# A change to a kernel

A Trainium2 kernel in raw Bass. Each change is traced through the code before it is run; then its result is given, and at the end why.

## The inputs

The reference program's inputs, by name, type and shape:

~~~text
x: float32 [4, 128, 128, 128]
L0_conv_ln0_g: float32 [128]
L0_conv_ln0_b: float32 [128]
L0_conv_ln1_g: float32 [128]
L0_conv_ln1_b: float32 [128]
L0_conv_ln2_g: float32 [128]
L0_conv_ln2_b: float32 [128]
L0_conv_W_out: float32 [128, 128]
L0_conv_W_whiten: float32 [128, 128]
L0_conv_W_key: float32 [512, 128]
L0_conv_W_recep: float32 [128, 128]
L0_conv_W_value: float32 [128, 512]
L0_ffn_router_w: float32 [128, 8]
L0_ffn_router_b: float32 [8]
L0_ffn_expert_w: float32 [8, 128, 128]
L0_ffn_expert_b: float32 [8, 128]
~~~

## The kernel

This version passes the check below.

~~~python
from contextlib import ExitStack
import concourse.bass as bass
from concourse import mybir
P = 128
TILES = 4
TOKENS = TILES * P
SLOTS = 2
UNROLL = 4
ACT = mybir.ActivationFunctionType
ALU = mybir.AluOpType
F32 = mybir.dt.float32
F32R = mybir.dt.float32r
U32 = mybir.dt.uint32
EPS_CHANNEL = 1e-6
EPS = 1e-5
DEPTH = 7
FIRST_LOOPED = 9
X, T0, T1, X1 = range(4)
Z3_TURN, Z2_TURN = 0, 1
SCALAR_TILE = 1
BLOCK = 32
PAIRS = 3
TANH_BLOCK = 1
def metaformer_layer(
    nc: bass.Bass,
    x: bass.AP,
    ln0_g: bass.AP,
    ln0_b: bass.AP,
    ln1_g: bass.AP,
    ln1_b: bass.AP,
    ln2_g: bass.AP,
    ln2_b: bass.AP,
    w_out_t: bass.AP,
    w_whiten: bass.AP,
    w_key_t: bass.AP,
    w_recep_t: bass.AP,
    w_value_t: bass.AP,
    router_w: bass.AP,
    router_b: bass.AP,
    expert_w: bass.AP,
    expert_b: bass.AP,
    identity: bass.AP,
    out: bass.AP,
):
    B, C, H, W = x.shape
    HID = w_key_t.shape[1]
    HB = HID // P
    E = router_w.shape[1]
    HALF = E // 2
    PER_IMAGE = H * W // TOKENS
    GROUPS = B * PER_IMAGE
    CHUNKS = 2 * TILES
    VECTOR_TILES = [t for t in range(TILES) if t != SCALAR_TILE]
    VECTORS = TILES - 1
    QUADS = P // BLOCK
    assert C == P and H * W % TOKENS == 0 and HALF * P == TOKENS and HB == 4 and E == 8
    ROUNDS = (GROUPS - 3 - FIRST_LOOPED) // UNROLL
    last_looped = FIRST_LOOPED + ROUNDS * UNROLL
    swapped = {GROUPS - 3: GROUPS - 2, GROUPS - 2: GROUPS - 3}
    x_groups = x.rearrange("b c h w -> b c (h w)").rearrange("b c (n t) -> c b n t", t=TOKENS)
    out_groups = out.rearrange("b c h w -> b c (h w)").rearrange("b c (n t) -> c b n t", t=TOKENS)
    with ExitStack() as ctx:
        def sb(name, shape, dt=F32):
            return ctx.enter_context(nc.sbuf_tensor(name, shape, dt))
        def sem(name):
            return ctx.enter_context(nc.semaphore(name))
        psum = ctx.enter_context(nc.psum_tensor("psum", [P, 8 * TOKENS], F32))
        bank = [psum[:, i * TOKENS:(i + 1) * TOKENS] for i in range(8)]
        turn_a, att, value, turn_b = bank[0], bank[1], bank[2], bank[7]
        hidden = [bank[3], bank[4], bank[5], bank[6]]
        expert_means, rout_means = (bank[2], bank[6]), bank[7][:, 0:router_w.shape[1]]
        expert_pairs = [psum[:, i * TOKENS:(i + 2) * TOKENS] for i in (3, 5, 1)]
        def tiled(t):
            return t[:].rearrange("p (t c) -> p t c", t=TILES)
        ident = sb("ident", [P, P])
        over_c = sb("over_c", [P, P])
        less_over_c = sb("less_over_c", [P, P])
        minus_half = sb("minus_half", [P, 3, TILES])
        eps_rows = sb("eps_rows", [P, 4, TILES])
        expert_ids = sb("expert_ids", [P, 2, E])
        g0_row = sb("g0_row", [P, C])
        b0_row = sb("b0_row", [P, C])
        cols = sb("cols", [P, 5])
        g1_col, b1_col, g2_col, b2_col, b2_less_g2 = (cols[:, i:i + 1] for i in range(5))
        wout = sb("wout", [P, C])
        wvalue = sb("wvalue", [P, HB, C])
        mix_hi = sb("mix_hi", [P, HID], F32R)
        mix_lo = sb("mix_lo", [P, HID], F32R)
        exp_hi = sb("exp_hi", [P, E * C], F32R)
        exp_lo = sb("exp_lo", [P, E * C], F32R)
        rout_parts = sb("rout_parts", [P, 2, BLOCK], F32R)
        whiten = sb("whiten", [P, C])
        keyrecep = sb("keyrecep", [P, HID + C])
        raw_exp = sb("raw_exp", [P, E * C])
        raw_rout = sb("raw_rout", [P, E])
        exp_bias = sb("exp_bias", [1, E * C])
        rout_bias = sb("rout_bias", [1, E])
        merged = sb("merged", [P, HID + C])
        scaled = sb("scaled", [P, HID + C])
        full = sb("full", [P, HID + C])
        full_exp = sb("full_exp", [P, E * C])
        full_rout = sb("full_rout", [P, E])
        x_in = sb("x_in", [P, SLOTS, TOKENS])
        x_tok = sb("x_tok", [P, UNROLL, TILES, C])
        bn = sb("bn", [P, 4, TILES // 2, 6])
        var_eps = sb("var_eps", [P, 4, TILES])
        neg_mean = sb("neg_mean", [P, 4, TILES])
        rstd = sb("rstd", [P, 4, TILES])
        shift = sb("shift", [P, 4, TILES])
        centred = sb("centred", [P, TILES, C])
        t0 = sb("t0", [P, SLOTS, TILES, C])
        z1 = sb("z1", [P, TILES, C])
        silu = sb("silu", [P, TOKENS])
        t1 = sb("t1", [P, UNROLL, TILES, C])
        z2 = sb("z2", [P, TILES, C])
        z2_full = sb("z2_full", [P, TOKENS])
        z2_hi = sb("z2_hi", [P, TOKENS], F32R)
        z2_lo = sb("z2_lo", [P, TOKENS], F32R)
        relu = sb("relu", [P, HB, TOKENS])
        squared = sb("squared", [P, HB, TOKENS])
        gate_tanh = sb("gate_tanh", [P, TOKENS])
        gated_kv = sb("gated_kv", [P, TOKENS])
        x1 = sb("x1", [P, UNROLL, TILES, C])
        z3 = sb("z3", [P, TILES, C])
        z3_hi = sb("z3_hi", [P, TOKENS], F32R)
        z3_lo = sb("z3_lo", [P, TOKENS], F32R)
        logits = sb("logits", [P, TILES, BLOCK])
        top_logit = sb("top_logit", [P, TILES, 8])
        top_index = sb("top_index", [P, TILES, 8], U32)
        top_id = sb("top_id", [P, TILES, 2])
        logit_gap = sb("logit_gap", [P, TILES])
        gap_tanh = sb("gap_tanh", [P, TILES])
        top_prob = sb("top_prob", [P, TILES, 2])
        one_hot = sb("one_hot", [P, TILES, 2, E])
        gates = sb("gates", [P, TILES, E])
        weighted = sb("weighted", [P, UNROLL, E, TOKENS])
        paced = sb("paced", [P, 3, UNROLL])
        y_out = sb("y_out", [P, SLOTS, TOKENS])
        ident_loaded, rows_loaded, mix_loaded, experts_loaded = (
            sem(n) for n in ("ident_loaded", "rows_loaded", "mix_loaded", "experts_loaded"))
        fills_ready, constants_ready = sem("fills_ready"), sem("constants_ready")
        merged_done, mix_means_done, expert_means_done = (
            sem(n) for n in ("merged_done", "mix_means_done", "expert_means_done"))
        rows_doubled, b2_less_g2_ready, merged_ready, scaled_ready = (
            sem(n) for n in ("rows_doubled", "b2_less_g2_ready", "merged_ready", "scaled_ready"))
        full_ready, weights_hi_ready, weights_split = (sem(n) for n in ("full_ready", "weights_hi_ready", "weights_split"))
        x_loaded = [sem(f"x_loaded{i}") for i in range(SLOTS)]
        y_stored = [sem(f"y_stored{i}") for i in range(SLOTS)]
        z1_turned, z2_turned, z3_turned = (sem(n) for n in ("z1_turned", "z2_turned", "z3_turned"))
        att_done, recep_done, value_done, router_done = (
            sem(n) for n in ("att_done", "recep_done", "value_done", "router_done"))
        last_y_turned, last_y_ready = sem("last_y_turned"), sem("last_y_ready")
        key_done = sem("key_done")
        experts_done = sem("experts_done")
        x_tok_ready, z1_ready, silu_ready, z2_ready, z2_hi_ready = (
            sem(n) for n in ("x_tok_ready", "z1_ready", "silu_ready", "z2_ready", "z2_hi_ready"))
        z2_full_ready = sem("z2_full_ready")
        relu_ready, squared_ready = sem("relu_ready"), sem("squared_ready")
        gate_ready, z3_ready, z3_hi_ready, gap_tanh_ready, y_ready = (
            sem(n) for n in ("gate_ready", "z3_ready", "z3_hi_ready", "gap_tanh_ready", "y_ready"))
        weighted_scalar_ready = sem("weighted_scalar_ready")
        bn_ready, var_eps_ready = sem("bn_ready"), sem("var_eps_ready")
        bn_x1_ready, var_x1_ready = sem("bn_x1_ready"), sem("var_x1_ready")
        centred_ready, t0_ready, t1_ready, z2_lo_ready = (
            sem(n) for n in ("centred_ready", "t0_ready", "t1_ready", "z2_lo_ready"))
        gated_kv_ready, x1_ready, z3_lo_ready = (sem(n) for n in ("gated_kv_ready", "x1_ready", "z3_lo_ready"))
        logits_ready = sem("logits_ready")
        top_logit_ready, top_index_ready, logit_gap_ready, top_id_ready, top_prob_ready, one_hot_ready, one_hot_weighted, gates_ready = (
            sem(n) for n in ("top_logit_ready", "top_index_ready", "logit_gap_ready", "top_id_ready", "top_prob_ready",
                             "one_hot_ready", "one_hot_weighted", "gates_ready"))
        weighted_ready = sem("weighted_ready")
        rstd_t_ready, shift_t_ready = sem("rstd_t_ready"), sem("shift_t_ready")
        rstd_x1_ready, shift_x1_ready = sem("rstd_x1_ready"), sem("shift_x1_ready")
        carried_ready = sem("carried_ready")
        halves_added, quarters_added, experts_added = (
            sem(n) for n in ("halves_added", "quarters_added", "experts_added"))
        y_sum_ready = sem("y_sum_ready")
        def y_group(place):
            return swapped.get(place, place) if isinstance(place, int) else place
        def direct(g):
            return isinstance(g, int) and g >= GROUPS - 2
        def count(g, per=1, extra=0):
            return (g + 1) * per + extra
        def live(g):
            return 0 <= g < GROUPS if isinstance(g, int) else True
        def wait_for(eng, semaphore, g, per=1, extra=0):
            if live(g):
                eng.wait_ge(semaphore, count(g, per, extra))
        def wait_first(eng, *choices):
            for semaphore, g, per, extra in choices:
                if live(g):
                    eng.wait_ge(semaphore, count(g, per, extra))
                    return
        def wait_weighted(eng, g, t):
            if t == SCALAR_TILE:
                eng.wait_ge(weighted_scalar_ready, count(g))
            else:
                eng.wait_ge(weighted_ready, count(g - 1, VECTORS, VECTOR_TILES.index(t) + 1))
        def quad(t, i):
            return t[i * BLOCK:(i + 1) * BLOCK, :].rearrange("r (j n) -> r j n", j=QUADS)
        def quad_of(groups, g, i):
            image = groups[:, g // PER_IMAGE, g % PER_IMAGE, :]
            return image[:, i * P:(i + 1) * P].rearrange("(j r) n -> r j n", r=BLOCK)
        def block_order(t):
            return t.rearrange("p (j t a) -> p t j a", j=QUADS, t=TILES)
        def tokens_of(t, j):
            return t[:].rearrange("c (t j r) -> c j t r", t=TILES, j=QUADS)[:, j]
        def lasts(place):
            return sum(direct(y_group(i)) for i in range(place + 1))
        def y_count(place):
            return place + 1 - lasts(place) if isinstance(place, int) else count(place)
        def statistics_rows(s):
            rows = [row for row, g in ((X, s + 1), (T0, s), (T1, s - 1)) if live(g)]
            return (rows[0], rows[-1] + 1) if rows else None
        def run_steps(eng, step, prepare={}):
            for s in range(FIRST_LOOPED):
                if s in prepare:
                    prepare[s]()
                step(s, s % UNROLL)
            with nc.Fori(0, ROUNDS, engines=(eng.engine,), hint_back_edge=True, head_slot={eng.engine: 0}) as turn:
                for i in range(UNROLL):
                    step(turn * UNROLL + FIRST_LOOPED + i, (FIRST_LOOPED + i) % UNROLL)
            for s in range(last_looped, GROUPS + DEPTH):
                step(s, s % UNROLL)
        block = ctx.enter_context(nc.Block())
        @block.sync
        def _(sp):
            def load(dst, source, loaded):
                sp.dma_start(dst, source).then_inc(loaded, 16)
            def load_x(g, k):
                wait_for(sp, x_tok_ready, g - 2)
                for i in range(QUADS):
                    sp.dma_start(quad(x_in[:, k, :], i), quad_of(x_groups, g, i)).then_inc(x_loaded[k], 16)
            load(ident[:], identity, ident_loaded)
            load_x(0, 0)
            load(g0_row[:], ln0_g.unsqueeze(0).to_broadcast([P, C]), rows_loaded)
            load(b0_row[:], ln0_b.unsqueeze(0).to_broadcast([P, C]), rows_loaded)
            load(wout[:], w_out_t, rows_loaded)
            load_x(1, 1)
            for i, column in enumerate((ln1_g, ln1_b, ln2_g, ln2_b)):
                load(cols[:, i:i + 1], column.unsqueeze(1), mix_loaded)
            load(whiten[:], w_whiten, mix_loaded)
            load(keyrecep[:, 0:HID], w_key_t, mix_loaded)
            load(keyrecep[:, HID:], w_recep_t, mix_loaded)
            load(raw_exp[:].rearrange("p (e c) -> p e c", e=E), expert_w.rearrange("e d c -> d e c"), experts_loaded)
            load(raw_rout[:], router_w, experts_loaded)
            load(exp_bias[:], expert_b.rearrange("e c -> (e c)").unsqueeze(0), experts_loaded)
            load(rout_bias[:], router_b.unsqueeze(0), experts_loaded)
            load(wvalue[:], w_value_t.rearrange("(j p) c -> p j c", p=P), experts_loaded)
            def step(s, q):
                k = q % SLOTS
                if live(s + 3):
                    load_x(s + 3, 1 - k)
                place = s - 7
                if live(place):
                    g = y_group(place)
                    if direct(g):
                        sp.wait_ge(last_y_ready, lasts(place))
                        for i in range(QUADS):
                            rows = slice(i * BLOCK, (i + 1) * BLOCK)
                            sp.dma_start(out_groups[rows, g // PER_IMAGE, g % PER_IMAGE, :], y_out[rows, 1 - k, :]).then_inc(y_stored[1 - k], 16)
                    else:
                        sp.wait_ge(y_ready, y_count(place))
                        for i in range(QUADS):
                            sp.dma_start(quad_of(out_groups, g, i), quad(y_out[:, 1 - k, :], i)).then_inc(y_stored[1 - k], 16)
            load_x(2, 0)
            run_steps(sp, step)
            for k in range(SLOTS):
                sp.wait_ge(y_stored[k], 64 * ((GROUPS + 1 - k) // 2))
        @block.tensor
        def _(pe):
            def split_product(dst, lhs_hi, lhs_lo, rhs_hi, rhs_lo):
                pe.matmul(dst, lhs_hi, rhs_hi, start=True, stop=False)
                pe.matmul(dst, lhs_hi, rhs_lo, start=False, stop=False)
                return pe.matmul(dst, lhs_lo, rhs_hi, start=False, stop=True)
            def prepare_experts():
                pe.wait_ge(experts_loaded, 16 * EXPERT_LOADS)
                pe.wait_ge(t1_ready, 1)
                for h, means in enumerate(expert_means):
                    part = slice(h * TOKENS, (h + 1) * TOKENS)
                    pe.matmul(means[:], less_over_c[:], raw_exp[:, part], start=True, stop=False)
                    pe.matmul(means[:], over_c[0:1, :], exp_bias[:, part], start=False, stop=True)
                pe.matmul(rout_means, less_over_c[:], raw_rout[:], start=True, stop=False)
                pe.matmul(rout_means, over_c[0:1, :], rout_bias[:], start=False, stop=True).then_inc(expert_means_done, 1)
            def prepare_mix():
                pe.wait_ge(mix_loaded, 16 * MIX_LOADS)
                pe.wait_ge(fills_ready, 1)
                pe.matmul(bank[3][:], whiten[:], keyrecep[:, 0:HID], start=True, stop=True)
                pe.matmul(bank[4][:, 0:C], whiten[:], keyrecep[:, HID:], start=True, stop=True).then_inc(merged_done, 1)
                prepare_experts()
                pe.wait_ge(scaled_ready, 1)
                pe.matmul(bank[5][:], over_c[:], scaled[:, 0:HID], start=True, stop=True)
                pe.matmul(bank[0][:, 0:C], over_c[:], scaled[:, HID:], start=True, stop=True).then_inc(mix_means_done, 1)
                pe.wait_ge(weights_split, 1)
                pe.wait_ge(full_ready, 2)
            def await_experts():
                pe.wait_ge(weights_split, 2)
            def turn(dst, src_tile, done):
                for i in range(TILES):
                    last = pe.transpose(dst[:, i * P:(i + 1) * P], src_tile(i), ident[:])
                last.then_inc(done, 1)
            def turn_sum(dst, slot, done):
                for e in range(E + 1):
                    for i in range(TILES):
                        tok = slice(i * P, (i + 1) * P)
                        last = pe.matmul(dst[:, tok], weighted[:, slot, e, tok] if e < E else x1[:, slot, i, :], ident[:],
                                         is_transpose=True, start=(e == 0 and i == 0), stop=(e == E), skip_group_check=True)
                last.then_inc(done, 1)
            def step(s, q):
                k = q % SLOTS
                g = s - 3
                if live(g):
                    wait_for(pe, squared_ready, g, HB)
                    if live(s - 5):
                        wait_weighted(pe, s - 5, 2)
                    else:
                        wait_for(pe, gated_kv_ready, s - 4)
                for t in range(TILES):
                    g = s - 3
                    if live(g):
                        for j in range(HB):
                            last = pe.matmul(value[:, t * C:(t + 1) * C], squared[:, j, t * P:(t + 1) * P], wvalue[:, j, :],
                                             start=(j == 0), stop=(j == HB - 1))
                        if t == TILES - 1:
                            last.then_inc(value_done, 1)
                    g = s - 4
                    if t == Z3_TURN and live(g):
                        wait_for(pe, z3_ready, g)
                        wait_for(pe, silu_ready, s - 2)
                        turn(turn_b, lambda t: z3[:, t, :], z3_turned)
                    g = s - 2
                    if t == Z2_TURN and live(g):
                        wait_for(pe, z2_ready, g)
                        wait_for(pe, gate_ready, s - 3)
                        turn(turn_a, lambda t: z2[:, t, :], z2_turned)
                g = s - 4
                if live(g):
                    wait_for(pe, z3_lo_ready, g)
                    if live(s - 5):
                        wait_weighted(pe, s - 5, 3)
                    else:
                        wait_for(pe, relu_ready, s - 3, HB)
                    for n, (part, moving) in enumerate(((0, z3_hi), (1, z3_hi), (0, z3_lo))):
                        for j in range(QUADS):
                            last = pe.matmul(hidden[1][j * BLOCK:(j + 1) * BLOCK, 0:P], rout_parts[:, part, :].bitcast(F32), tokens_of(moving, j).bitcast(F32),
                                             start=(n == 0), stop=(n == 2), tile_position=(0, j * BLOCK))
                    last.then_inc(router_done, 1)
                g = s - 1
                if live(g):
                    wait_for(pe, z1_ready, g)
                    wait_first(pe, (z3_lo_ready, s - 4, 1, 0), (silu_ready, s - 2, 1, 0))
                    turn(turn_b, lambda t: z1[:, t, :], z1_turned)
                wait_for(pe, z2_lo_ready, s - 2)
                for j in range(HB):
                    g = s - 2
                    if live(g):
                        if j == 1:
                            wait_first(pe, (logits_ready, s - 4, 1, 0), (relu_ready, s - 3, HB, 0))
                        elif live(s - 5):
                            wait_weighted(pe, s - 5, 3 if j == 0 else 1)
                        else:
                            wait_for(pe, relu_ready, s - 3, HB)
                        cut = slice(j * P, (j + 1) * P)
                        split_product(hidden[j][:], mix_hi[:, cut], mix_lo[:, cut], z2_hi[:], z2_lo[:]).then_inc(key_done, 1)
                g = s - 1
                if live(g):
                    wait_for(pe, silu_ready, g)
                    if isinstance(g, int) and g == 0:
                        pe.wait_ge(rows_doubled, 1)
                    if live(s - 5):
                        wait_weighted(pe, s - 5, 2)
                    else:
                        wait_for(pe, t1_ready, s - 2)
                    for t in range(TILES):
                        last = pe.matmul(att[:, t * C:(t + 1) * C], silu[:, t * P:(t + 1) * P], wout[:], start=True, stop=True)
                    last.then_inc(att_done, 1)
                g = s - 2
                if live(g):
                    wait_for(pe, z2_full_ready, g)
                    for t in range(TILES):
                        tok = slice(t * P, (t + 1) * P)
                        last = pe.matmul(turn_a[:, t * C:(t + 1) * C], z2_full[:, tok], full[:, HID:], start=True, stop=True)
                    last.then_inc(recep_done, 1)
                place = s - 7
                g = y_group(place)
                if live(place) and direct(g):
                    wait_weighted(pe, g, SCALAR_TILE)
                    wait_weighted(pe, g, TILES - 1)
                    pe.wait_ge(z3_lo_ready, count(GROUPS - 1))
                    if lasts(place) > 1:
                        pe.wait_ge(last_y_ready, lasts(place) - 1)
                    turn_sum(turn_b, g % UNROLL, last_y_turned)
                g = s - 4
                if live(g):
                    for c in range(CHUNKS):
                        t, h = divmod(c, 2)
                        if c == 1:
                            wait_first(pe, (relu_ready, s - 2, HB, c + 1 - HB), (logits_ready, g, 1, 0))
                        elif c < HB:
                            if live(s - 2):
                                wait_for(pe, relu_ready, s - 2, HB, c + 1 - HB)
                            elif c == 0:
                                wait_weighted(pe, g - 1, 3)
                            else:
                                wait_weighted(pe, g - 1, 1)
                        elif c == 4:
                            if live(s - 1):
                                wait_for(pe, t1_ready, s - 1)
                            else:
                                wait_weighted(pe, g - 1, 2)
                        elif c == 5:
                            if live(s - 3):
                                wait_for(pe, gated_kv_ready, s - 3)
                            else:
                                wait_weighted(pe, g - 1, 2)
                        elif c >= 2 * PAIRS:
                            wait_weighted(pe, g, t - PAIRS)
                        tok, cut = slice(t * P, (t + 1) * P), slice(h * TOKENS, (h + 1) * TOKENS)
                        split_product(expert_pairs[t % PAIRS][:, cut], z3_hi[:, tok], z3_lo[:, tok], exp_hi[:, cut], exp_lo[:, cut]
                                      ).then_inc(experts_done, 1)
            pe.wait_ge(ident_loaded, 16)
            run_steps(pe, step, {2: prepare_mix, 4: await_experts})
        @block.scalar
        def _(act):
            def normalise(dst, src, row, ready):
                for t in range(TILES):
                    last = act.activation(dst[:, t, :], src[:, t, :], ACT.Identity,
                                          bias=shift[:, row, t:t + 1], scale=rstd[:, row, t:t + 1])
                last.then_inc(ready, 1)
            def step(s, q):
                k = q % SLOTS
                g = s - 4
                if live(g):
                    wait_for(act, z3_turned, g)
                    wait_for(act, experts_done, g - 1, CHUNKS)
                    act.activation(z3_hi[:], turn_b[:], ACT.Identity, bias=1.0).then_inc(z3_hi_ready, 1)
                g = s - 2
                if live(g):
                    wait_for(act, z2_turned, g)
                    wait_for(act, recep_done, g - 1)
                    act.activation(z2_hi[:], turn_a[:], ACT.Identity, bias=1.0).then_inc(z2_hi_ready, 1)
                g = s - 1
                if live(g):
                    act.wait_ge(shift_t_ready, count(g))
                    wait_for(act, z1_turned, g - 1)
                    normalise(z1, t0[:, 1 - k], T0, z1_ready)
                g = s - 2
                if live(g):
                    wait_for(act, z2_lo_ready, g)
                    act.activation(z2_full[:], turn_a[:], ACT.Identity, bias=1.0).then_inc(z2_full_ready, 1)
                g = s - 1
                if live(g):
                    wait_for(act, z1_turned, g)
                    wait_for(act, att_done, g - 1)
                    act.activation(silu[:], turn_b[:], ACT.Silu, bias=b1_col, scale=g1_col).then_inc(silu_ready, 1)
                for j in range(HB + 1):
                    g = s - 2
                    if live(g):
                        if j < HB:
                            act.wait_ge(key_done, count(g - 1, HB, j + 1))
                            act.activation(relu[:, j, :], hidden[j][:], ACT.Relu).then_inc(relu_ready, 1)
                        if j == 1:
                            wait_for(act, value_done, g - 1)
                        if j > 0:
                            act.wait_ge(relu_ready, count(g - 1, HB, j))
                            act.activation(squared[:, j - 1, :], relu[:, j - 1, :], ACT.Square).then_inc(squared_ready, 1)
                    g = s - 4
                    if j == TANH_BLOCK and live(g):
                        wait_for(act, logit_gap_ready, g)
                        act.activation(gap_tanh[:], logit_gap[:], ACT.Tanh, scale=0.5).then_inc(gap_tanh_ready, 1)
                g = s - 2
                if live(g):
                    wait_for(act, recep_done, g)
                    wait_for(act, gated_kv_ready, g - 1)
                    act.activation(gate_tanh[:], turn_a[:], ACT.Tanh, scale=0.5).then_inc(gate_ready, 1)
                place = s - 7
                if live(place) and direct(y_group(place)):
                    act.wait_ge(last_y_turned, lasts(place))
                    act.wait_ge(y_stored[1 - k], load_count(place - 2, 1 - k))
                    act.activation(y_out[:, 1 - k, :].rearrange("c (i t a) -> c t i a", i=QUADS, t=TILES),
                                   turn_b[:].rearrange("c (t i a) -> c t i a", i=QUADS, t=TILES), ACT.Copy).then_inc(last_y_ready, 1)
                g = s - 3
                if live(g):
                    act.wait_ge(shift_x1_ready, count(g))
                    wait_for(act, z3_turned, g - 1)
                    normalise(z3, x1[:, (q - 3) % UNROLL], X1, z3_ready)
                g = s - 4
                if live(g):
                    wait_for(act, gates_ready, g)
                    wait_for(act, y_ready, g - UNROLL)
                    t = SCALAR_TILE
                    act.wait_ge(experts_done, count(g - 1, CHUNKS, 2 * t + 2))
                    for e in range(E):
                        last = act.activation(weighted[:, q, e, t * C:(t + 1) * C], expert_pairs[t % PAIRS][:, e * C:(e + 1) * C], ACT.Copy,
                                              scale=gates[:, t, e:e + 1])
                    last.then_inc(weighted_scalar_ready, 1)
                g = s - 1
                if live(g):
                    act.wait_ge(shift_t_ready, count(s))
                    wait_for(act, z2_turned, g - 1)
                    normalise(z2, t1[:, (q - 1) % UNROLL], T1, z2_ready)
            act.wait_ge(mix_loaded, 16 * MIX_LOADS)
            run_steps(act, step)
        @block.vector
        def _(dve):
            def prepare_rows():
                dve.wait_ge(rows_loaded, 16 * ROW_LOADS)
                dve.tensor_scalar(g0_row[:], g0_row[:], 2.0 * (1.0 + EPS) ** -0.5, None, ALU.mult)
                dve.tensor_scalar(b0_row[:], b0_row[:], 2.0, None, ALU.mult)
                dve.tensor_scalar(wout[:], wout[:], 2.0, None, ALU.mult).then_inc(rows_doubled, 1)
                dve.wait_ge(rows_doubled, 1)
                dve.wait_ge(constants_ready, 1)
            def prepare_mix():
                dve.wait_ge(mix_loaded, 16 * MIX_LOADS)
                dve.tensor_tensor(b2_less_g2, b2_col, g2_col, ALU.subtract).then_inc(b2_less_g2_ready, 1)
                dve.wait_ge(merged_done, 1)
                dve.tensor_copy(merged[:, 0:HID], bank[3][:])
                dve.tensor_copy(merged[:, HID:], bank[4][:, 0:C]).then_inc(merged_ready, 1)
                dve.wait_ge(b2_less_g2_ready, 1)
                dve.wait_ge(merged_ready, 1)
                dve.tensor_scalar(scaled[:], merged[:], b2_less_g2, None, ALU.mult).then_inc(scaled_ready, 1)
                dve.wait_ge(mix_means_done, 1)
                dve.scalar_tensor_tensor(full[:, 0:HID], merged[:, 0:HID], g2_col, bank[5][:], ALU.mult, ALU.add)
                dve.scalar_tensor_tensor(full[:, HID:HID + C], merged[:, HID:], g2_col, bank[0][:, 0:C], ALU.mult, ALU.add
                                         ).then_inc(full_ready, 1)
                dve.wait_ge(full_ready, 1)
                dve.tensor_copy(mix_hi[:], full[:, 0:HID]).then_inc(weights_hi_ready, 1)
                dve.wait_ge(weights_hi_ready, 1)
                dve.tensor_tensor(mix_lo[:], full[:, 0:HID], mix_hi[:].bitcast(F32), ALU.subtract).then_inc(weights_split, 1)
                dve.wait_ge(expert_means_done, 1)
                for h, means in enumerate(expert_means):
                    part = slice(h * TOKENS, (h + 1) * TOKENS)
                    dve.tensor_tensor(full_exp[:, part], means[:], raw_exp[:, part], ALU.add)
                dve.tensor_tensor(full_rout[:], rout_means, raw_rout[:], ALU.add).then_inc(full_ready, 1)
            def prepare_experts():
                dve.wait_ge(full_ready, 2)
                dve.wait_ge(weights_split, 1)
                dve.tensor_copy(exp_hi[:], full_exp[:])
                dve.tensor_copy(rout_parts[:, 0, 0:E], full_rout[:]).then_inc(weights_hi_ready, 1)
                dve.wait_ge(weights_hi_ready, 2)
                dve.tensor_tensor(exp_lo[:], full_exp[:], exp_hi[:].bitcast(F32), ALU.subtract)
                dve.tensor_tensor(rout_parts[:, 1, 0:E], full_rout[:], rout_parts[:, 0, 0:E].bitcast(F32), ALU.subtract
                                  ).then_inc(weights_split, 1)
            def pair_statistics(src, row, pairs=range(TILES // 2)):
                for i in pairs:
                    last = dve.bn_stats(bn[:, row, i, :], src[:, 2 * i:2 * i + 2, :].rearrange("p j c -> p c j"))
                return last
            moments = bn[:].rearrange("p r i (j f) -> p r (i j) f", j=2)
            def moments_to_rows(rows, done):
                dve.tensor_scalar(neg_mean[:, rows], moments[:, rows, :, 1], -1.0, None, ALU.mult)
                dve.scalar_tensor_tensor(var_eps[:, rows], moments[:, rows, :, 2], 1.0 / C, eps_rows[:, rows], ALU.mult, ALU.add
                                         ).then_inc(done, 1)
            def turn_x(g, q, k):
                dve.wait_ge(x_loaded[k], load_count(g, k))
                wait_for(dve, carried_ready, g - UNROLL, 16)
                dve.transpose(x_tok[:, q].rearrange("p t (j r) -> p t j r", r=BLOCK), block_order(x_in[:, k, :])).then_inc(x_tok_ready, 1)
            def make_centred(g, q):
                dve.wait_ge(rstd_t_ready, count(g))
                for t in range(TILES):
                    last = dve.scalar_tensor_tensor(centred[:, t, :], x_tok[:, q, t, :], neg_mean[:, X, t:t + 1], g0_row[:],
                                                    ALU.add, ALU.mult)
                last.then_inc(centred_ready, 1)
            def prepare_first():
                turn_x(0, 0, 0)
                prepare_rows()
                dve.wait_ge(x_tok_ready, 1)
                pair_statistics(x_tok[:, 0], X).then_inc(bn_ready, 1)
                dve.wait_ge(bn_ready, 1)
                moments_to_rows(slice(X, X + 1), var_eps_ready)
                turn_x(1, 1, 1)
                make_centred(0, 0)
                dve.wait_ge(x_tok_ready, 2)
                pair_statistics(x_tok[:, 1], X)
            def step(s, q):
                k = q % SLOTS
                if live(s):
                    dve.wait_ge(centred_ready, count(s))
                    for t in range(TILES):
                        last = dve.scalar_tensor_tensor(t0[:, k, t, :], centred[:, t, :], rstd[:, X, t:t + 1], b0_row[:],
                                                        ALU.mult, ALU.add)
                    last.then_inc(t0_ready, 1)
                if live(s - 4):
                    wait_for(dve, z3_hi_ready, s - 4)
                    dve.scalar_tensor_tensor(z3_lo[:], turn_b[:], 1.0, z3_hi[:].bitcast(F32), ALU.add, ALU.subtract
                                             ).then_inc(z3_lo_ready, 1)
                if live(s - 2):
                    wait_for(dve, z2_hi_ready, s - 2)
                    dve.scalar_tensor_tensor(z2_lo[:], turn_a[:], 1.0, z2_hi[:].bitcast(F32), ALU.add, ALU.subtract
                                             ).then_inc(z2_lo_ready, 1)
                if live(s - 3):
                    wait_for(dve, value_done, s - 3)
                    if not live(s - 2):
                        wait_for(dve, gate_ready, s - 3)
                    dve.scalar_tensor_tensor(gated_kv[:], gate_tanh[:], 1.0, value[:], ALU.add, ALU.mult
                                             ).then_inc(gated_kv_ready, 1)
                if live(s - 4):
                    wait_for(dve, router_done, s - 4)
                    dve.transpose(logits[:].rearrange("p t e -> p (t e)"), hidden[1][:, 0:P]).then_inc(logits_ready, 1)
                if live(s - 3):
                    dve.wait_ge(gated_kv_ready, count(s - 3))
                    wait_for(dve, carried_ready, s - 3, 16)
                    wait_for(dve, y_sum_ready, s - 7, 16)
                    dve.tensor_tensor(x1[:, (q - 3) % UNROLL], tiled(gated_kv), t1[:, (q - 3) % UNROLL], ALU.add).then_inc(x1_ready, 1)
                wait_for(dve, logits_ready, s - 4)
                if live(s):
                    dve.wait_ge(t0_ready, count(s))
                    last_bn = pair_statistics(t0[:, k], T0)
                if live(s - 4):
                    for t in range(TILES):
                        last = dve.max(top_logit[:, t, :], logits[:, t, 0:E])
                    last.then_inc(top_logit_ready, 1)
                if live(s - 3):
                    dve.wait_ge(x1_ready, count(s - 3))
                    pair_statistics(x1[:, (q - 3) % UNROLL], X1, range(1))
                if live(s - 4):
                    dve.wait_ge(top_logit_ready, count(s - 4))
                    dve.tensor_tensor(logit_gap[:], top_logit[:, :, 1], top_logit[:, :, 0], ALU.subtract).then_inc(logit_gap_ready, 1)
                if live(s - 3):
                    pair_statistics(x1[:, (q - 3) % UNROLL], X1, range(1, TILES // 2)).then_inc(bn_x1_ready, 1)
                if live(s - 4):
                    for t in range(TILES):
                        last = dve.max_index(top_index[:, t, :], top_logit[:, t, :], logits[:, t, 0:E])
                    last.then_inc(top_index_ready, 1)
                if live(s - 3):
                    dve.wait_ge(bn_x1_ready, count(s - 3))
                    wait_for(dve, shift_x1_ready, s - 4)
                    moments_to_rows(slice(X1, X1 + 1), var_x1_ready)
                if live(s - 4):
                    dve.wait_ge(top_index_ready, count(s - 4))
                    dve.tensor_copy(top_id[:], top_index[:, :, 0:2]).then_inc(top_id_ready, 1)
                    wait_for(dve, gap_tanh_ready, s - 4)
                    dve.tensor_scalar(top_prob[:, :, 0], gap_tanh[:], -0.5, 0.5, ALU.mult, ALU.add)
                    dve.tensor_scalar(top_prob[:, :, 1], gap_tanh[:], 0.5, 0.5, ALU.mult, ALU.add).then_inc(top_prob_ready, 1)
                    dve.wait_ge(top_id_ready, count(s - 4))
                    for j in range(2):
                        last = dve.tensor_tensor(one_hot[:, :, j, :], expert_ids[:, 0:1, :].to_broadcast([P, TILES, E]),
                                                 top_id[:, :, j:j + 1].to_broadcast([P, TILES, E]), ALU.is_equal)
                    last.then_inc(one_hot_ready, 1)
                if live(s - 1):
                    wait_for(dve, att_done, s - 1)
                    dve.tensor_tensor(t1[:, (q - 1) % UNROLL], tiled(att), t0[:, 1 - k], ALU.add).then_inc(t1_ready, 1)
                if live(s - 4):
                    dve.wait_ge(top_prob_ready, count(s - 4))
                    dve.wait_ge(one_hot_ready, count(s - 4))
                    dve.tensor_tensor(one_hot[:], one_hot[:], top_prob[:].unsqueeze(3).to_broadcast([P, TILES, 2, E]), ALU.mult
                                      ).then_inc(one_hot_weighted, 1)
                if live(s - 1):
                    dve.wait_ge(t1_ready, count(s - 1))
                    last_bn = pair_statistics(t1[:, (q - 1) % UNROLL], T1)
                rows = statistics_rows(s)
                if rows:
                    last_bn.then_inc(bn_ready, 1)
                if live(s - 4):
                    dve.wait_ge(one_hot_weighted, count(s - 4))
                    dve.tensor_tensor(gates[:], one_hot[:, :, 0, :], one_hot[:, :, 1, :], ALU.add).then_inc(gates_ready, 1)
                if rows:
                    dve.wait_ge(bn_ready, count(s + 1))
                    if not isinstance(s, int) or s > 0:
                        dve.wait_ge(shift_t_ready, count(s - 1))
                    moments_to_rows(slice(*rows), var_eps_ready)
                def weigh(t):
                    dve.wait_ge(experts_done, count(s - 5, CHUNKS, 2 * t + 2))
                    dve.tensor_tensor(weighted[:, q, :, t * C:(t + 1) * C], expert_pairs[t % PAIRS].rearrange("p (e c) -> p e c", e=E),
                                      gates[:, t, :].unsqueeze(2).to_broadcast([P, E, C]), ALU.mult).then_inc(weighted_ready, 1)
                place = s - 7
                if live(place) and not direct(y_group(place)):
                    g = y_group(place)
                    slot = g % UNROLL if isinstance(g, int) else (q - 7) % UNROLL
                    wait_for(dve, y_sum_ready, g, 16)
                    if live(place - 2):
                        dve.wait_ge(y_stored[1 - k], load_count(place - 2, 1 - k))
                    dve.transpose(block_order(y_out[:, 1 - k, :]), weighted[:, slot, 0].rearrange("p (t j r) -> p t j r", t=TILES, r=BLOCK)
                                  ).then_inc(y_ready, 1)
                if live(s - 4):
                    dve.wait_ge(gates_ready, count(s - 4))
                    weigh(0)
                if live(s + 2):
                    turn_x(s + 2, (q + 2) % UNROLL, k)
                    dve.wait_ge(x_tok_ready, count(s + 2))
                    pair_statistics(x_tok[:, (q + 2) % UNROLL], X)
                if live(s - 4):
                    weigh(2)
                    weigh(3)
                if live(s + 1):
                    make_centred(s + 1, (q + 1) % UNROLL)
            run_steps(dve, step, {0: prepare_first, 2: prepare_mix, 3: prepare_experts})
        @block.gpsimd
        def _(pool):
            pool.memset(over_c[:], 1.0 / C)
            pool.memset(less_over_c[:], -1.0 / C).then_inc(fills_ready, 1)
            for e in range(E):
                pool.memset(expert_ids[:, :, e:e + 1], float(e))
            for row, eps in ((X, EPS * EPS_CHANNEL / (1.0 + EPS)), (T1, 4 * EPS), (T0, 4 * EPS), (X1, EPS)):
                pool.memset(eps_rows[:, row, :], eps)
            pool.memset(rout_parts[:].bitcast(F32), 0.0)
            pool.memset(minus_half[:], -0.5).then_inc(constants_ready, 1)
            pool.wait_ge(constants_ready, 1)
            def step(s, q):
                k = q % SLOTS
                def add_halves(slot, n, done):
                    pool.dma_start(weighted[:, slot, 0:n].rearrange("p e t -> p (e t)"),
                                   weighted[:, slot, n:2 * n].rearrange("p e t -> p (e t)"), accum_op=ALU.add).then_inc(done, 16)
                def add_tokens(dst, src, done):
                    pool.dma_start(dst, src, accum_op=ALU.add).then_inc(done, 16)
                if live(s - 5) and not direct(s - 5):
                    wait_weighted(pool, s - 5, SCALAR_TILE)
                    wait_weighted(pool, s - 5, TILES - 1)
                    pool.tensor_tensor(paced[:, 0, q:q + 1], minus_half[:, 0, 0:1], minus_half[:, 0, 0:1], ALU.add)
                    add_halves((q - 5) % UNROLL, 4, halves_added)
                if live(s - 2):
                    wait_for(pool, z2_ready, s - 2)
                    if live(s + 1):
                        wait_for(pool, x_tok_ready, s + 1)
                    else:
                        wait_for(pool, carried_ready, s - 3, 16)
                if not direct(s - 6):
                    wait_for(pool, quarters_added, s - 6, 16)
                if live(s - 2) or live(s - 6):
                    pool.tensor_tensor(paced[:, 1, q:q + 1], minus_half[:, 0, 0:1], minus_half[:, 0, 0:1], ALU.add)
                if live(s - 2):
                    slot = (q - 2) % UNROLL
                    add_tokens(t1[:, slot].rearrange("p t c -> p (t c)"), x_tok[:, slot].rearrange("p t c -> p (t c)"), carried_ready)
                if live(s - 6) and not direct(s - 6):
                    add_halves((q - 6) % UNROLL, 1, experts_added)
                if live(s - 3):
                    wait_for(pool, var_x1_ready, s - 3)
                    wait_for(pool, z3_ready, s - 4)
                    pool.tensor_tensor(rstd[:, X1], var_eps[:, X1], minus_half[:, 0], ALU.pow).then_inc(rstd_x1_ready, 1)
                    wait_for(pool, rstd_x1_ready, s - 3)
                    pool.tensor_tensor(shift[:, X1], neg_mean[:, X1], rstd[:, X1], ALU.mult).then_inc(shift_x1_ready, 1)
                if live(s - 6) and not direct(s - 6):
                    wait_for(pool, experts_added, s - 6, 16)
                    wait_for(pool, y_sum_ready, s - 7, 16)
                    pool.tensor_tensor(paced[:, 2, q:q + 1], minus_half[:, 0, 0:1], minus_half[:, 0, 0:1], ALU.add)
                    slot = (q - 6) % UNROLL
                    add_tokens(weighted[:, slot, 0], x1[:, slot].rearrange("p t c -> p (t c)"), y_sum_ready)
                if statistics_rows(s):
                    pool.wait_ge(var_eps_ready, count(s + 1))
                if not direct(s - 5):
                    wait_for(pool, halves_added, s - 5, 16)
                if live(s) or live(s - 1):
                    lo, hi = (X if live(s + 1) else T0 if live(s) else T1), (T1 if live(s - 1) else T0) + 1
                    wait_for(pool, z1_ready, s - 1)
                    wait_for(pool, z2_ready, s - 2)
                    wait_for(pool, t0_ready, s)
                    pool.tensor_tensor(rstd[:, lo:hi], var_eps[:, lo:hi], minus_half[:, 0:hi - lo], ALU.pow).then_inc(rstd_t_ready, 1)
                    rows = slice(max(lo, T0), hi)
                    pool.wait_ge(rstd_t_ready, count(s + 1))
                    pool.tensor_tensor(shift[:, rows], neg_mean[:, rows], rstd[:, rows], ALU.mult).then_inc(shift_t_ready, 1)
                if live(s - 5) and not direct(s - 5):
                    add_halves((q - 5) % UNROLL, 2, quarters_added)
            pool.wait_ge(var_eps_ready, 1)
            pool.tensor_tensor(rstd[:, X], var_eps[:, X], minus_half[:, 0], ALU.pow).then_inc(rstd_t_ready, 1)
            run_steps(pool, step)
ROW_LOADS, MIX_LOADS, EXPERT_LOADS = 3, 7, 5
def load_count(g, k):
    return (g // 2 + 1) * 64 if isinstance(g, int) else (g - k + 2) * 32
def kernel(**inputs):
    import numpy as np
    import concourse.bacc as bacc
    from concourse.bass_utils import run_bass_kernel_spmd
    p = "L0_conv_"
    arrays = {
        "x": inputs["x"],
        "ln0_g": inputs[p + "ln0_g"], "ln0_b": inputs[p + "ln0_b"],
        "ln1_g": inputs[p + "ln1_g"], "ln1_b": inputs[p + "ln1_b"],
        "ln2_g": inputs[p + "ln2_g"], "ln2_b": inputs[p + "ln2_b"],
        "w_out_t": np.asarray(inputs[p + "W_out"]).T,
        "w_whiten": inputs[p + "W_whiten"],
        "w_key_t": np.asarray(inputs[p + "W_key"]).T,
        "w_recep_t": np.asarray(inputs[p + "W_recep"]).T,
        "w_value_t": np.asarray(inputs[p + "W_value"]).T,
        "router_w": inputs["L0_ffn_router_w"], "router_b": inputs["L0_ffn_router_b"],
        "expert_w": inputs["L0_ffn_expert_w"], "expert_b": inputs["L0_ffn_expert_b"],
        "identity": np.eye(P, dtype=np.float32),
    }
    arrays = {f"in_{n}": np.ascontiguousarray(a) for n, a in arrays.items()}
    nc = bacc.Bacc("TRN2", target_bir_lowering=False, num_devices=1)
    args = [nc.dram_tensor(n, a.shape, mybir.dt.from_np(a.dtype), kind="ExternalInput").ap() for n, a in arrays.items()]
    args.append(nc.dram_tensor("out", arrays["in_x"].shape, F32, kind="ExternalOutput").ap())
    metaformer_layer(nc, *args)
    result = run_bass_kernel_spmd(nc, [arrays], core_ids=[0])
    return result.results[0]["out"]
~~~

## The check

Each version is built for the chip and then run in the instruction-level simulator with its race detector on. The run must end, and the outputs must be finite and agree with the reference within bounds. A version can fail by a data race, a semaphore race, a deadlock, NaN or inf, wrong values, a read of memory that it has not written, or a refusal by the build. The simulator fills memory that was never written with NaN and refuses most reads of bytes that still belong to an earlier tile.

## Change 1, to the kernel above

~~~diff
--- before.py
+++ after.py
@@ -88,7 +88,6 @@
         mix_lo = sb("mix_lo", [P, HID], F32R)
         exp_hi = sb("exp_hi", [P, E * C], F32R)
         exp_lo = sb("exp_lo", [P, E * C], F32R)
-        rout_parts = sb("rout_parts", [P, 2, BLOCK], F32R)
         whiten = sb("whiten", [P, C])
         keyrecep = sb("keyrecep", [P, HID + C])
         raw_exp = sb("raw_exp", [P, E * C])
@@ -99,7 +98,7 @@
         scaled = sb("scaled", [P, HID + C])
         full = sb("full", [P, HID + C])
         full_exp = sb("full_exp", [P, E * C])
-        full_rout = sb("full_rout", [P, E])
+        full_rout = sb("full_rout", [P, BLOCK])
         x_in = sb("x_in", [P, SLOTS, TOKENS])
         x_tok = sb("x_tok", [P, UNROLL, TILES, C])
         bn = sb("bn", [P, 4, TILES // 2, 6])
@@ -122,6 +121,7 @@
         gated_kv = sb("gated_kv", [P, TOKENS])
         x1 = sb("x1", [P, UNROLL, TILES, C])
         z3 = sb("z3", [P, TILES, C])
+        z3_full = sb("z3_full", [P, TOKENS])
         z3_hi = sb("z3_hi", [P, TOKENS], F32R)
         z3_lo = sb("z3_lo", [P, TOKENS], F32R)
         logits = sb("logits", [P, TILES, BLOCK])
@@ -154,7 +154,7 @@
         experts_done = sem("experts_done")
         x_tok_ready, z1_ready, silu_ready, z2_ready, z2_hi_ready = (
             sem(n) for n in ("x_tok_ready", "z1_ready", "silu_ready", "z2_ready", "z2_hi_ready"))
-        z2_full_ready = sem("z2_full_ready")
+        z2_full_ready, z3_full_ready = sem("z2_full_ready"), sem("z3_full_ready")
         relu_ready, squared_ready = sem("relu_ready"), sem("squared_ready")
         gate_ready, z3_ready, z3_hi_ready, gap_tanh_ready, y_ready = (
             sem(n) for n in ("gate_ready", "z3_ready", "z3_hi_ready", "gap_tanh_ready", "y_ready"))
@@ -335,15 +335,14 @@
                         turn(turn_a, lambda t: z2[:, t, :], z2_turned)
                 g = s - 4
                 if live(g):
-                    wait_for(pe, z3_lo_ready, g)
+                    wait_for(pe, z3_full_ready, g)
                     if live(s - 5):
                         wait_weighted(pe, s - 5, 3)
                     else:
                         wait_for(pe, relu_ready, s - 3, HB)
-                    for n, (part, moving) in enumerate(((0, z3_hi), (1, z3_hi), (0, z3_lo))):
-                        for j in range(QUADS):
-                            last = pe.matmul(hidden[1][j * BLOCK:(j + 1) * BLOCK, 0:P], rout_parts[:, part, :].bitcast(F32), tokens_of(moving, j).bitcast(F32),
-                                             start=(n == 0), stop=(n == 2), tile_position=(0, j * BLOCK))
+                    for j in range(QUADS):
+                        last = pe.matmul(hidden[1][j * BLOCK:(j + 1) * BLOCK, 0:P], full_rout[:], tokens_of(z3_full, j),
+                                         start=True, stop=True, tile_position=(0, j * BLOCK))
                     last.then_inc(router_done, 1)
                 g = s - 1
                 if live(g):
@@ -434,6 +433,8 @@
                     wait_for(act, z3_turned, g)
                     wait_for(act, experts_done, g - 1, CHUNKS)
                     act.activation(z3_hi[:], turn_b[:], ACT.Identity, bias=1.0).then_inc(z3_hi_ready, 1)
+                    wait_for(act, router_done, g - 1)
+                    act.activation(z3_full[:], turn_b[:], ACT.Identity, bias=1.0).then_inc(z3_full_ready, 1)
                 g = s - 2
                 if live(g):
                     wait_for(act, z2_turned, g)
@@ -531,16 +532,13 @@
                 for h, means in enumerate(expert_means):
                     part = slice(h * TOKENS, (h + 1) * TOKENS)
                     dve.tensor_tensor(full_exp[:, part], means[:], raw_exp[:, part], ALU.add)
-                dve.tensor_tensor(full_rout[:], rout_means, raw_rout[:], ALU.add).then_inc(full_ready, 1)
+                dve.tensor_tensor(full_rout[:, 0:E], rout_means, raw_rout[:], ALU.add).then_inc(full_ready, 1)
             def prepare_experts():
                 dve.wait_ge(full_ready, 2)
                 dve.wait_ge(weights_split, 1)
-                dve.tensor_copy(exp_hi[:], full_exp[:])
-                dve.tensor_copy(rout_parts[:, 0, 0:E], full_rout[:]).then_inc(weights_hi_ready, 1)
+                dve.tensor_copy(exp_hi[:], full_exp[:]).then_inc(weights_hi_ready, 1)
                 dve.wait_ge(weights_hi_ready, 2)
-                dve.tensor_tensor(exp_lo[:], full_exp[:], exp_hi[:].bitcast(F32), ALU.subtract)
-                dve.tensor_tensor(rout_parts[:, 1, 0:E], full_rout[:], rout_parts[:, 0, 0:E].bitcast(F32), ALU.subtract
-                                  ).then_inc(weights_split, 1)
+                dve.tensor_tensor(exp_lo[:], full_exp[:], exp_hi[:].bitcast(F32), ALU.subtract).then_inc(weights_split, 1)
             def pair_statistics(src, row, pairs=range(TILES // 2)):
                 for i in pairs:
                     last = dve.bn_stats(bn[:, row, i, :], src[:, 2 * i:2 * i + 2, :].rearrange("p j c -> p c j"))
@@ -581,6 +579,7 @@
                     last.then_inc(t0_ready, 1)
                 if live(s - 4):
                     wait_for(dve, z3_hi_ready, s - 4)
+                    wait_for(dve, z3_full_ready, s - 4)
                     dve.scalar_tensor_tensor(z3_lo[:], turn_b[:], 1.0, z3_hi[:].bitcast(F32), ALU.add, ALU.subtract
                                              ).then_inc(z3_lo_ready, 1)
                 if live(s - 2):
@@ -692,7 +691,7 @@
                 pool.memset(expert_ids[:, :, e:e + 1], float(e))
             for row, eps in ((X, EPS * EPS_CHANNEL / (1.0 + EPS)), (T1, 4 * EPS), (T0, 4 * EPS), (X1, EPS)):
                 pool.memset(eps_rows[:, row, :], eps)
-            pool.memset(rout_parts[:].bitcast(F32), 0.0)
+            pool.memset(full_rout[:], 0.0)
             pool.memset(minus_half[:], -0.5).then_inc(constants_ready, 1)
             pool.wait_ge(constants_ready, 1)
             def step(s, q):
~~~

### Trace

1. The diff, hunk by hunk.
   - `rout_parts` [P, 2, 32] F32R is removed.
   - `full_rout` grows from [P, 8] to [P, 32] F32.
   - `z3_full` [P, 512] F32 and semaphore `z3_full_ready` are added.
   - PE router: its wait changes from `z3_lo_ready` to `z3_full_ready`. Twelve matmuls become four, reading `full_rout` and `z3_full` into `hidden[1]` (bank 4).
   - ACT: a wait on `router_done` g-1 and a second read of `turn_b` (bank 7) into `z3_full` are added.
   - DVE setup: `full_rout[:, 0:E]` is written, both `rout_parts` writes go, and the increments move to the `exp_hi` and `exp_lo` writes.
   - DVE step: a wait on `z3_full_ready` precedes `z3_lo`.
   - Pool: the memset moves from `rout_parts` to `full_rout`.

2. Who writes all 32 columns of `full_rout` before PE reads them? Pool runs `pool.memset(full_rout[:], 0.0)`, then the `minus_half` memset increments `constants_ready`. DVE waits for it in `prepare_rows` at step 0. At step 2 DVE writes columns 0 to 7 from bank 7. PE first reads at s=4, after `await_experts` waits `weights_split` 2, which a later DVE instruction increments. Zeros and values are both there.

3. Do the moved increments keep their counts? `weights_hi_ready` gets 1 from `mix_hi` and 1 from `exp_hi`; the wait is for 2. `weights_split` gets 1 from `mix_lo` and 1 from `exp_lo`. `full_ready` still reaches 2. The counts stand.

4. Are the new operands legal? The stationary operand is F32 [128, 32], the moving one F32 [128, 128] (four groups of 32), the output 32 partitions at 0, 32, 64, 96 with matching `tile_position`. The old operands were bitcast to F32 with these same shapes. The Trainium skill's TensorE page requires the output's start partition to equal the column tile, and it does. Each column tile owns its own quadrant, so `start=True` in one clears no other's bits. ACT reads PSUM and writes SBUF, which is allowed.

5. Space: `z3_full` adds 2048 bytes, `full_rout` adds 96, `rout_parts` frees 256. Growth is 1888 bytes per partition. The largest buffer, `weighted`, takes 64 KiB and the whole comes to roughly 185 KiB against about 208 KiB usable.

6. Can ACT's second read of bank 7 meet another engine there? Order at s=4, g=0: `z3_turned` 1, ACT `z3_hi`, ACT `z3_full`, then DVE, which waits `z3_hi_ready` 1 and `z3_full_ready` 1 before reading `turn_b`. PE's next turn into bank 7 is z1 at g=3, behind `z3_lo_ready` 1. ACT and DVE are serialised.

7. Can `z3_full` be overwritten while PE reads it? At s=5 ACT waits `router_done` count(0) = 1, after the four matmuls of g=0. At s=4 the wait is skipped because -1 is not live. A cycle through this wait would need router g-1 to depend on ACT's step for g; it depends on `z3_full_ready` g-1 and step s-1 weighing, so there is none.

8. What did the removed `wait_for(pe, z3_lo_ready, g)` cover besides the router? The expert products later in the same PE step read `z3_lo[:, tok]` in the third matmul of `split_product`. Question: does another PE wait precede them?
   - s=4: s-1=3 is live, so the z1 turn's `wait_first(pe, (z3_lo_ready, s - 4, 1, 0), ...)` waits for 1. Covered.
   - A looped step: every index counts as live, so the same wait covers it.
   - s=GROUPS: s-1=GROUPS-1 is live. Covered.
   - s=GROUPS+1: the z1 block is skipped. `wait_for(pe, z2_lo_ready, s - 2)` has s-2=GROUPS-1 live, and DVE issues `z2_lo` after `z3_lo` of that step. DVE is strict FIFO per the Trainium skill's PSUM page, and the kernel's own grouped writes put their increment on the last one. Covered.

9. s=GROUPS+2, g=GROUPS-2, by hand on PE:
   - Value block for GROUPS-1: waits `squared_ready` and `wait_weighted(pe, GROUPS-3, 2)`.
   - z3 turn: waits `z3_ready`; the `silu_ready` wait for GROUPS is not live.
   - Router: waits `z3_full_ready` count(GROUPS-2) and `wait_weighted(pe, GROUPS-3, 3)`.
   - z1 turn: skipped. `z2_lo_ready` for GROUPS: skipped. Key, att, recep: skipped.
   - place=GROUPS-5: not direct, so `turn_sum` is skipped with its `z3_lo_ready` wait.
   - Experts, c=0: `live(s - 2)` is false, so `elif c == 0: wait_weighted(pe, g - 1, 3)` runs. That is DVE's `weigh(3)` of step GROUPS+1, before this step's `z3_lo` on DVE.
   - The product for c=0 then reads `z3_lo[:, 0:128]`.

10. Does any of those waits imply DVE's `z3_lo` write for GROUPS-2? `z3_full_ready` is incremented by ACT before DVE may start that write: DVE waits on the same semaphore. `squared_ready` and `z3_ready` come from ACT work of the previous step. The weighted waits are from DVE's previous step. None follows the write. The first wait that would is c=1's `logits_ready` count(g), since DVE issues the logits transpose after `z3_lo`; but it comes after c=0 has been issued.

11. The result at c=0 is a PE read of `z3_lo` and a DVE write of the same bytes, with no order between them. s=GROUPS+3 (g=GROUPS-1) has the same waits and the same opening. `z3_hi` is safe there, since `z3_full_ready` follows its ACT write.

12. Does the next z3 turn overwrite bank 7 under DVE's read? At s=GROUPS+3 PE has passed c=1's `logits_ready` for GROUPS-2, later than that `z3_lo` read. This one closes.

13. Forecast: the router rewrite, its zero fill and bank 7 all hold. The removed wait had also guarded `z3_lo` for the expert products, and other waits replace it only through s=GROUPS+1. At s=GROUPS+2 chunk 0 reads `z3_lo` unordered with its write. The missing order holds on every schedule, so a data race should be reported; wrong values would be secondary.

Verdict before the run: it fails with a data race (chance of passing: 4 in 100).

### Result

The version failed with a data race.

~~~text
RaceCondition: Single-core race (core 0)
READ(z3_lo) without proper synchronization with prior op WRITE(z3_lo) which is DVE instruction #5984, but this READ is only synchronized with DVE instructions through #5983.
Prior Instruction I-4724 : DVE TensorScalarPtr wait:S[z3_full_ready]>=127 out=[dt.float32r@z3_lo_set:[[512, 128], [1, 512]]] in=[dt.float32@psum_set+3584:[[4096, 128], [1, 512]], 1, dt.float32@z3_hi_set:[[512, 128], [1, 512]]] op0=AluOpType.add reverse0=False op1=AluOpType.subtract reverse1=False apply_transpose=False is_tensor_scalar_addr=False is_scalar_tensor_tensor=True is_tensor_tensor_scan=False negate_second_output=False  update:S[z3_lo_ready]++1
Current Instruction I-2120 :  PE Matmult out=[dt.float32@psum_set+1536:[[4096, 128], [1, 512]]] in=[dt.float32r@exp_hi_set:[[1024, 128], [1, 512]], dt.float32r@z3_lo_set:[[512, 128], [1, 128]]] start_tensor_calc=False stop_tensor_calc=True tile_size=(128, 128) tile_position=(0, 0)  update:S[experts_done]++1
~~~

## Trying a fix

Steps 9 to 11 found it. `z3_full_ready` >= 127 marks group 126, the first unguarded drain group; instruction I-2120 reads `z3_lo` at columns 0 to 127, knowing DVE only through #5983, before write #5984. One `z3_lo_ready` wait ahead of chunk 0 also serves the last group.

~~~diff
--- before.py
+++ after.py
@@ -392,4 +392,5 @@
                 g = s - 4
                 if live(g):
+                    wait_for(pe, z3_lo_ready, g)
                     for c in range(CHUNKS):
                         t, h = divmod(c, 2)
~~~

Every expert product now follows the `z3_lo` write of its own group, and the router keeps its lighter wait. DVE reaches that write after work of earlier steps and the `z3` turn, `z3_hi` and `z3_full`, none of which needs this step's expert products, so no cycle arises. Counts and space are unchanged. The remaining risk is a fault elsewhere in the router rewrite that the race hid, such as its new bank 4 ordering or its values. Chance of passing: 93 in 100.

The patched version passed the check.

The pass confirms that the fault was the missing order and that no second fault lay behind it in the simulator; the patched version was not run on a chip. The patch cures the race by waiting for the write itself. In the last two groups it asks slightly more than the race needs: chunk 0's first two matmuls read `z3_hi` and not `z3_lo`, yet now wait too. Taking 126 as the first unguarded group uses 128 groups, the count that the printed shape of `x` and `TOKENS` give.

## Why change 1 failed

The deciding rule is the Trainium skill's architecture page: engines run in parallel and synchronise only through semaphores. Before the change, the router's own `wait_for(pe, z3_lo_ready, g)` stood ahead of the expert products in PE's program order, in the drain steps as well. The change removed that wait and put none in its place ahead of chunk 0 in the last two groups, so a chip could read a stale `z3_lo` in the failing version (not run).

The trace in hindsight. The forecast was right. Steps 8 to 10 decided it, following the removed wait to chunk 0 of s=GROUPS+2.

Step 11 is false in "has the same waits": at s=GROUPS+3, s-3=GROUPS is not live, so the value block's `squared_ready` and `wait_weighted(pe, s - 5, 2)` are gone. The opening in chunk 0 remains, and the added wait covers that step too.

Step 7 is off by one in "step s-1 weighing": with g=s-4, router g-1 runs in PE step s-1 and waits for group s-6, which DVE weighs in step s-2. Its conclusion that there is no cycle stands.

The pass of the patched version settles for the simulator the doubts closed in steps 2 to 7, including the zero fill, bank 7 and the `router_done` wait.

To carry over. When a wait is removed or moved to another semaphore, check every later access that it had ordered, reads and writes alike, on the same engine and on engines that rely on that engine's signals. Run the first and the drain steps by hand, since there the `live` guards can drop the other waits that cover an access in the loop.
